# A change to a kernel

A Trainium2 kernel in raw Bass. Each change is traced through the code before it is run; then its result is given, and at the end why.

## The inputs

From the reference program:

~~~python
kernel_name = 'mk_flamingo_gated_d4_seqx_r8_5169d8'
~~~

The reference program's inputs, by name, type and shape:

~~~text
x: float32 [8, 128, 128]
ctx_1024: float32 [8, 128, 128]
g_xattn: float32 [4]
g_ffn: float32 [4]
L0_xattn_Wi_w: float32 [8, 384]
L0_xattn_Wi_b: float32 [8]
L0_xattn_Wf_w: float32 [8, 384]
L0_xattn_Wf_b: float32 [8]
L0_xattn_gn_w: float32 [128]
L0_xattn_gn_b: float32 [128]
L0_ffn_Wg: float32 [128, 8]
L0_ffn_W_in: float32 [8, 128, 512]
L0_ffn_W_out: float32 [8, 256, 128]
L1_xattn_W: float32 [128, 256]
L1_xattn_b: float32 [128]
L1_ffn_w_gate: float32 [384, 128]
L1_ffn_w_up: float32 [384, 128]
L1_ffn_w_down: float32 [128, 384]
L2_xattn_Wk1: float32 [16, 128, 8]
L2_xattn_Wv1: float32 [16, 128, 8]
L2_xattn_Wq1: float32 [16, 128, 8]
L2_xattn_Wo1: float32 [128, 128]
L2_xattn_bo1: float32 [128]
L2_xattn_Wk2: float32 [16, 128, 8]
L2_xattn_Wv2: float32 [16, 128, 8]
L2_xattn_Wq2: float32 [16, 128, 8]
L2_xattn_Wo2: float32 [128, 128]
L2_xattn_bo2: float32 [128]
L2_xattn_Wf: float32 [128, 128]
L2_xattn_bf: float32 [128]
L2_xattn_g1: float32 [128]
L2_xattn_b1: float32 [128]
L2_xattn_g2: float32 [128]
L2_xattn_b2: float32 [128]
L2_xattn_g3: float32 [128]
L2_xattn_b3: float32 [128]
L2_ffn_router_w: float32 [8, 128]
L2_ffn_w13: float32 [8, 128, 512]
L2_ffn_w2: float32 [8, 256, 128]
L3_xattn_Wq: float32 [128, 128]
L3_xattn_bq: float32 [128]
L3_xattn_Wk: float32 [128, 128]
L3_xattn_bk: float32 [128]
L3_xattn_Wv: float32 [128, 128]
L3_xattn_bv: float32 [128]
L3_xattn_Wo: float32 [128, 128]
L3_xattn_bo: float32 [128]
L3_ffn_gate_W: float32 [128, 8]
L3_ffn_W1: float32 [8, 128, 64]
L3_ffn_b1: float32 [8, 64]
L3_ffn_W2: float32 [8, 64, 128]
L3_ffn_b2: float32 [8, 128]
L3_ffn_Ws1: float32 [128, 64]
L3_ffn_bs1: float32 [64]
L3_ffn_Ws2: float32 [64, 128]
L3_ffn_bs2: float32 [128]
L3_ffn_route_scale: float32 []
~~~

## The kernel

This version passes the check below. Parts that the changes do not touch are left out, as marked.

~~~python
from contextlib import ExitStack
import concourse.bass as bass
from concourse import mybir
F32 = mybir.dt.float32
F16 = mybir.dt.float16
BF16 = mybir.dt.bfloat16
I16 = mybir.dt.int16
I32 = mybir.dt.int32
ALU = mybir.AluOpType
ACT = mybir.ActivationFunctionType
AX = mybir.AxisListType
NB = 8
P = 128
D = 128
NE = 8
F = 256
CAP = 320
I1 = 384
H0, D0 = 8, 16
HA, DA = 16, 8
SLOT0, SLOTA = 64, 32
PSUM_BANKS, BANK = 8, 512
MASKED = -1.0e30
MAGIC = 12582912.0
QMAX = 32767.0
QMAX4 = 7.0
FPS = 2
HALF = 4
CUTS = [(0, 512), (512, 1536), (1536, 2560), (2560, 3072)]
NORMS = {"x0_norm": 1e-5, "x0_group": 1e-5, "x1_norm": 1e-5, "x1_out": 1e-5, "f1_down": 1e-5, "a_wo": 1e-6,
         "b_wo": 0.25e-6, "b_f": 1e-6, "b_last": 1e-5, "x3_norm": 1e-5, "c_wo": 1e-5}
EPS = sorted(set(NORMS.values()))
NORM_OF = {"x0_z": "x0_norm", "f0_z": "x0_group", "x1_z": "x1_norm", "f1_z": "x1_out", "x2_z": "f1_down",
           "a_norm": "a_wo", "b_norm": "b_wo", "b_last": "b_f", "f2_z": "b_last", "x3_z": "x3_norm", "f3_z": "c_wo"}
Z_STAGES = ("x0_z", "f0_z", "x1_z", "f1_z", "x2_z", "f2_z", "x3_z", "f3_z")
T_STAGES = tuple(s[:2] + "_t" for s in Z_STAGES)
ATT = ["stack", "max", "again", "exp", "av", "back", "wt"]
CHAINS = {
    "n0": ["x0_norm", "x0_z", "x0_t", "x0_gate"],
    "fg": ["x0_forget"],
    "s0": ["split0"],
    "w1": ["w1"],
    "w8": ["w8_scale", "w8_units", "w8_whole", "w8_back", "w8"],
    "x0": ["x0_split", "x0_stack", "x0_score", "x0_value", "x0_back", "x0_group", "f0_z", "f0_t"],
    "r0": ["f0_route", "f0_count"],
    "rt": ["router", "scale_rows"],
# ... lines 47 to 50 left out
    "x1": ["x1_norm", "x1_z", "x1_t", "x1_out", "f1_z", "f1_t"],
    "q1": ["f1_scale"],
    "u1": ["f1_up"],
    "g1": ["f1_gate", "f1_prod", "f1_out"],
    "x2": ["f1_down", "x2_z", "x2_t", "a_kv"] + ["a_" + s for s in ATT[:-2]] + ["b_kv", "a_back", "a_wt", "a_wo", "a_norm", "b_qt", "b_q"]
          + ["b_" + s for s in ATT] + ["b_wo", "b_norm", "b_ft", "b_f", "b_last", "f2_z", "f2_t"],
    "r2": ["f2_route"],
    "f2": ["f2_up", "f2_cut", "f2_down"],
    "x3": ["x3_norm", "x3_z", "x3_t", "c_kv"] + ["c_" + s for s in ATT] + ["c_wo", "f3_z", "f3_t"],
    "r3": ["f3_route", "f3_up", "f3_gt", "f3_gate", "f3_down", "f3_back"],
}
BATCHES = [(b, b, b // HALF) for b in range(NB)]
EXPERTS = [((e, g), e, g) for g in range(FPS) for e in range(NE)]
HALVES = [(g, 0, g) for g in range(FPS)]
ITEMS = {
    "n0": BATCHES, "x0": BATCHES, "x1": BATCHES, "x2": BATCHES, "x3": BATCHES, "ck": BATCHES, "f0": EXPERTS, "f2": EXPERTS,
    "r2": HALVES, "r3": HALVES,
    "s0": [(e, e, 0) for e in range(NE)], "so": [(e, e, 0) for e in range(NE)], "s2": [(e, e, 0) for e in range(NE)],
    "w8": [(i, i, 0) for i in range(3)], "u1": [((c, g), FPS * c + g, 0) for c in range(3) for g in range(FPS)],
}
PLACE = {
    "x0_norm": [1, 2, 3, 5, 7, 9, 11, 13], "x0_z": [4, 6, 8, 10, 12, 19, 24, 25],
    "x0_t": [14, 15, 20, 21, 26, 28, 29, 32], "x0_gate": [16, 17, 22, 23, 27, 31, 33, 34],
    "x0_split": [18, 30, 38, 45, 47, 53, 59, 66], "x0_forget": [35], "split0": [41, 72, 81, 94, 95, 103, 105, 107],
    "x0_stack": [36, 37, 42, 50, 55, 61, 67, 76], "x0_score": [39, 40, 48, 54, 60, 65, 74, 82],
    "x0_value": [43, 44, 51, 57, 63, 70, 78, 85], "x0_back": [46, 52, 58, 64, 71, 79, 83, 86],
    "x0_group": [49, 56, 62, 69, 77, 84, 90, 92], "f0_z": [68, 73, 75, 80, 88, 96, 97, 98],
    "f0_t": [87, 89, 91, 93, 99, 101, 104, 106], "w1": [100],
    "f0_up": [102, 110, 115, 118, 120, 123, 127, 131, 135, 139, 144, 149, 152, 156, 165, 172], "f0_route": [108],
    "f0_cut": [109, 113, 117, 119, 122, 126, 130, 133, 137, 140, 145, 150, 154, 163, 169, 175], "f0_count": [111],
    "router": [112], "f0_down": [114, 116, 121, 124, 125, 129, 134, 138, 143, 146, 153, 161, 162, 168, 174, 181],
    "w8_scale": [128, 136, 148], "w8_units": [132, 151, 167], "w8_whole": [141, 170, 184],
    "x1_norm": [142, 155, 158, 160, 183, 185, 187, 189], "x1_z": [147, 159, 166, 171, 186, 191, 193, 201],
    "x1_t": [157, 176, 182, 197, 202, 203, 205, 210], "w8_back": [164, 173, 226],
    "x1_out": [177, 178, 188, 199, 204, 206, 214, 215], "split2": [179, 212, 218, 221, 233, 235, 243, 251],
    "f1_z": [180, 192, 208, 209, 211, 216, 219, 223], "split_out": [190, 195, 198, 220, 227, 236, 239, 265],
    "ctx_kv": [194, 245, 246, 247, 248, 249, 250, 254], "w8": [196, 224, 232],
    "f1_t": [200, 207, 213, 217, 222, 225, 228, 229], "f1_scale": [230], "f1_up": [234, 237, 238, 240, 241, 242],
    "f1_gate": [244], "scale_rows": [231], "f1_prod": [252], "f1_out": [253],
    "f1_down": [255, 256, 258, 260, 262, 266, 270, 276], "x2_z": [257, 259, 261, 264, 268, 274, 279, 295],
    "x2_t": [263, 267, 271, 273, 277, 282, 285, 311], "a_kv": [269, 272, 275, 280, 286, 287, 296, 319],
    "a_stack": [278, 281, 283, 288, 292, 303, 310, 331], "a_max": [284, 290, 293, 299, 306, 316, 327, 338],
    "a_again": [289, 294, 300, 309, 321, 326, 342, 355], "a_exp": [291, 298, 305, 314, 324, 335, 347, 362],
    "a_av": [297, 304, 313, 323, 334, 349, 363, 367], "b_kv": [301, 307, 318, 329, 339, 357, 369, 381],
    "a_back": [302, 312, 325, 336, 346, 358, 375, 383], "a_wt": [308, 317, 330, 340, 351, 370, 384, 389],
# ... lines 96 to 118 left out
def schedule():
    steps = []
    for phase, names in CHAINS.items():
        items = [item for item, _, _ in ITEMS.get(phase, [(0, 0, 0)])]
        for name in names:
            steps += [(place, name, item) for place, item in zip(PLACE[name], items)]
    return [("setup", 0)] + [(name, item) for _, name, item in sorted(steps, key=lambda step: step[0])]
UNITS = {
    "setup": ["ctx0", "ctx1", "gate_w"], "w1": ["u", "bq"], "w8": ["u"], "router": ["u"],
    "x0_forget": ["csum", "at", "m"], "x0_stack": ["qk", "am"], "x0_score": ["e0", "e1", "s0", "s1"],
    "x0_value": ["u"], "x0_back": ["u"], "f0_route": ["logit"], "f0_count": ["cum", "total"], "x1_out": ["u"], "f1_scale": ["b"],
    "f1_up": ["up", "gate"], "f1_gate": ["b"], "f1_prod": ["b"], "f1_out": ["b"], "f1_down": ["u"],
    "ctx_kv": ["u"], "b_qt": ["t"], "b_q": ["q"], "b_ft": ["t"], "b_f": ["f"], "f2_route": ["logit"],
    "f3_route": ["logit"], "f3_gt": ["gt"], "f3_up": [f"h{k}" for k in range(5)],
    "f3_gate": [f"gate{k}" for k in range(4)],
    "f3_down": ["o"], "f3_back": ["back"],
}
UNITS |= {t: ["u"] for t in T_STAGES}
UNITS |= {f + "_up": ["a0", "g0", "a1", "g1"] for f in ("f0", "f2")} | {f + "_down": ["u"] for f in ("f0", "f2")}
for _m in "abc":
    UNITS |= {_m + "_kv": [] if _m == "b" else ["qkv"], _m + "_stack": ["qk"], _m + "_max": [f"s{i}" for i in range(4)],
              _m + "_again": ["q"], _m + "_exp": [f"t{i}" for i in range(4)], _m + "_av": ["av"], _m + "_back": ["back"],
              _m + "_wt": ["t"], _m + "_wo": ["wo"]}
def psum_units(stage, item):
    if stage == "x0_gate":
        return ["gates"] if item == 0 else []
    return UNITS.get(stage, [])
WARM = {
    ("setup", 0): 9, ("x0_t", 0): 2, ("x0_t", 1): 2, ("x0_t", 2): 2, ("x0_t", 3): 2, ("x0_forget", 0): 8,
    ("x0_stack", 0): 3, ("x0_value", 0): 2, ("x0_back", 0): 1, ("x0_score", 2): 1, ("x0_back", 1): 1,
    ("x0_stack", 4): 2, ("x0_value", 3): 5, ("x0_score", 4): 2, ("x0_stack", 5): 2, ("x0_value", 4): 1,
    ("x0_value", 5): 1, ("x0_back", 4): 1, ("x0_score", 6): 2, ("x0_stack", 7): 2, ("x0_value", 6): 4,
    ("x0_score", 7): 2, ("x0_back", 6): 3, ("x0_value", 7): 3, ("x0_back", 7): 5, ("f0_t", 0): 2, ("f0_t", 2): 5,
    ("f0_t", 3): 3, ("f0_t", 5): 6, ("f0_up", (0, 0)): 1, ("f0_t", 6): 2, ("f0_t", 7): 1, ("f0_route", 0): 2,
    ("f0_up", (1, 0)): 3, ("f0_count", 0): 7, ("x1_out", 1): 2, ("f0_down", (7, 1)): 1, ("x1_t", 2): 2,
    ("x1_out", 2): 1, ("ctx_kv", 0): 2, ("w8", 0): 1, ("x1_t", 3): 1, ("x1_out", 3): 4, ("x1_t", 5): 3,
    ("x1_out", 5): 3, ("x1_t", 7): 1, ("f1_t", 2): 5, ("f1_t", 3): 1, ("f1_t", 4): 4, ("f1_t", 7): 3,
    ("f1_scale", 0): 1, ("f1_up", (0, 0)): 4, ("f1_gate", 0): 5, ("ctx_kv", 1): 6, ("ctx_kv", 4): 8,
    ("ctx_kv", 5): 5, ("ctx_kv", 6): 7, ("f1_prod", 0): 4, ("f1_out", 0): 8, ("ctx_kv", 7): 1, ("x2_t", 0): 1,
    ("a_back", 5): 2, ("a_av", 7): 1, ("b_stack", 3): 1, ("b_qt", 4): 1, ("b_q", 4): 1, ("a_wt", 7): 1,
    ("b_exp", 2): 1, ("b_max", 5): 1, ("b_ft", 0): 2, ("b_wt", 2): 2, ("b_stack", 7): 3, ("b_f", 1): 2,
    ("b_exp", 5): 2, ("b_again", 6): 1, ("b_again", 7): 1, ("b_wt", 4): 1, ("b_ft", 3): 4, ("b_wt", 5): 2,
    ("f2_t", 2): 1, ("b_back", 7): 1, ("b_ft", 4): 1, ("b_f", 4): 1, ("f2_up", (2, 0)): 1, ("b_f", 5): 1,
    ("f2_down", (5, 0)): 1, ("c_kv", 3): 3, ("c_av", 0): 1, ("x3_t", 4): 1, ("c_av", 1): 1, ("c_exp", 2): 3,
    ("c_again", 3): 2, ("c_stack", 4): 1, ("c_max", 4): 1, ("c_wt", 2): 1, ("c_exp", 4): 1, ("c_exp", 5): 1,
    ("c_back", 7): 3, ("f3_t", 6): 1, ("f3_route", 1): 3, ("f3_up", 1): 5, ("f3_gate", 1): 3,
}
class Banks:
    def __init__(self, order, psum, full, free):
        self.psum, self.full, self.free = psum, full, free
        self.place = {}
        n = 0
        for stage, item in order:
            for name in psum_units(stage, item):
                self.place[stage, item, name] = (n % PSUM_BANKS, n // PSUM_BANKS)
                n += 1
    def tile(self, *key):
        k, _ = self.place[key]
        return self.psum[:, k * BANK:(k + 1) * BANK]
    def take(self, pe, *key):
        k, turn = self.place[key]
        if turn:
            pe.wait_ge(self.free[k], turn)
        return self.psum[:, k * BANK:(k + 1) * BANK]
    def freed(self, *key):
        k, turn = self.place[key]
        return self.free[k], turn + 1
    def filled_at(self, *key):
        k, turn = self.place[key]
        return self.full[k], turn + 1
    def fill(self, ins, *key):
        ins.then_inc(self.full[self.place[key][0]], 1)
    def filled(self, eng, *key):
        k, turn = self.place[key]
        eng.wait_ge(self.full[k], turn + 1)
    def emptied(self, eng, *key):
        k, turn = self.place[key]
        eng.wait_ge(self.free[k], turn + 1)
    def get(self, eng, *key):
        self.filled(eng, *key)
        return self.tile(*key)
class Chain:
    def __init__(self, eng, own):
        self.eng, self.own, self.count, self.last = eng, own, {}, None
    def do(self, ins, sem=None):
        sem = self.own if sem is None else sem
        if isinstance(sem, tuple):
            ins.then_inc(sem[0], 1)
            self.last = sem
            return
        ins.then_inc(sem, 1)
        n = self.count[sem.name] = self.count.get(sem.name, 0) + 1
        self.last = (sem, n)
    def sync(self):
        self.eng.wait_ge(*self.last)
def bc(ap, shape):
    return ap.to_broadcast(list(shape))
def gated_stack(nc, t):
    order = schedule()
    with ExitStack() as ctx:
        def sb(name, shape, dt=F32):
            return ctx.enter_context(nc.sbuf_tensor(name, shape, dt))
        sems = {}
        def sem(name):
            if name not in sems:
                sems[name] = ctx.enter_context(nc.semaphore(name))
            return sems[name]
# ... lines 226 to 246 left out
        stage_f32 = sb("stage_f32", [P, NE * 2 * F])
        split = {"f0": sb("split0", [P, 2 * NE * 2 * F // 2]), "f2": sb("split2", [P, 2 * NE * 2 * F // 2])}
        phase = sb("phase", [P, 8192])
        work = sb("work", [P, 4096])
# ... lines 251 to 275 left out
        wif = t1f[0:2 * H0, 0:3 * D]
        late = sb("late", [P, NB * (HA * (DA + 1) + SLOTA - DA - 1)])
        w1 = late[:, 0:2 * D]
        w1T = sb("w1T", [P, 2, D])
# ... lines 280 to 317 left out
        def vec(name):
            return rows[:, vecs.index(name), :]
# ... lines 320 to 357 left out
        qs = sb("qs", [P, NB, HA, SLOTA], F16)
        ks = sb("ks", [P, NB, HA, SLOTA], F16)
# ... lines 360 to 363 left out
        mst, am, q0, k0, qk0, avT0, sq = carve(
            phase, ((NB * H0, SLOT0), F16), ((2, 8, P), F16), ((2, H0, SLOT0), F16),
            ((2, H0, SLOT0), F16), ((2, 8, P), F16), ((2, 2, P), F32), ((2, D), F32))
# ... lines 367 to 390 left out
        def col(tile, name, n=1):
            return tile[:, q_of[name]:q_of[name] + n]
        psum = ctx.enter_context(nc.psum_tensor("psum", [P, PSUM_BANKS * BANK], F32))
# ... lines 394 to 396 left out
        def turns(*stages):
            return {o: n for n, o in enumerate(o for o in order if o[0] in stages)}
# ... lines 399 to 409 left out
        def groups(tile, n):
            return tile.rearrange("p (i g) q -> p g i q", g=n)
        def as16(tile):
            return tile.bitcast(F16)
# ... lines 414 to 461 left out
        for g, _, _ in loads:
            n_loads[g] = n_loads.get(g, 0) + 16
        def loaded(eng, *groups):
            for g in groups:
                eng.wait_ge(sem("loaded_" + g), n_loads[g])
        @block.sync
        def _(sp):
            with nc.allow_non_contiguous_dma(reason="weights laid out once"):
                for g, dst, src in loads:
                    if g == "win2" and dst is win:
                        sp.wait_ge(sem("win_split"), NE)
                    if g == "win2" and dst is not win:
                        sp.wait_ge(sem("wout_split"), NE)
                    sp.dma_start(dst, src).then_inc(sem("loaded_" + g), 16)
            for b in range(NB):
                if b % HALF < 2:
                    sp.wait_ge(sem("x_final"), b // HALF + 1)
                else:
                    banks.emptied(sp, "f3_back", b // HALF, "back")
                sp.dma_start(t["out"][b], x[:, b, :]).then_inc(done, 16)
            sp.wait_ge(done, 16 * NB)
        @block.gpsimd
        def _(pool):
            ch = Chain(pool, sem("pool_step"))
            def rsqrt(col, ready):
                pool.wait_ge(*ready)
                ch.do(pool.tensor_tensor(rstd[:, col:col + 1], mv[:, col, 1:2], mhalf[:, 0:1], ALU.pow), sem("rstd_ready"))
            for stage, b in order:
                if stage == "setup":
                    ch.do(pool.memset(ident[:, :], 0.0))
                    ch.do(pool.memset(minus16[:, :], -1.0))
# ... lines 493 to 507 left out
                    ch.do(pool.affine_select(out=maskQ[:, :, :], in_=maskQ[:, :, :], compare_op=ALU.is_ge,
                                             fill=MASKED, base=0, pattern=[[0, 4], [-1, P]], channel_multiplier=1),
                          sem("const_ready"))
                elif stage == "x0_forget":
                    ch.do(pool.memset(reset[:, :, :], 1.0))
                    ch.sync()
                    ch.do(pool.memset(reset[:, :, 0:1], 0.0))
                    banks.filled(pool, "x0_forget", 0, "csum")
                    ch.do(pool.tensor_scalar(tri[:, :], tri[:, :], -1.0, None, ALU.add), sem("tri_less"))
                    for e in range(NE):
                        ch.do(pool.memset(rank[:, :, e:e + 1], float(NE - e)), sem("route_consts") if e == NE - 1 else None)
                elif stage == "x0_split":
                    if b == 0:
                        loaded(pool, "c")
                        pool.wait_ge(sem("stack_zeros"), 1)
                    cb = c[:, b, :].rearrange("p (h d) -> p h d", h=H0)
# ... lines 524 to 530 left out
                    if b == 0:
                        loaded(pool, "gn")
                        pool.wait_ge(sem("tg_ready"), 1)
                        i = vecs.index("L0_xattn_gn_w")
                        ch.do(pool.tensor_scalar(rows[:, i:i + 2, :], rows[:, i:i + 2, :], tg[:, 0:1], None, ALU.mult))
                        ch.sync()
                    pool.wait_ge(sem("x0_z"), b + 1)
                    ch.do(pool.tensor_tensor(x[:, b, :], x[:, b, :], vec("L0_xattn_gn_b"), ALU.add), sem("x_biased"))
                elif stage == "a_exp":
                    for j in range(4):
                        banks.emptied(pool, stage, b, f"t{j}")
                        o = pT[:, pt_turn["a", b] % 2, j, :, :]
                        ch.do(pool.affine_select(out=o, in_=o, compare_op=ALU.is_ge, fill=0.0, base=0,
                                                 pattern=[[0, 4], [1, P]], channel_multiplier=-1), sem("causal"))
                elif stage in ("split0", "split2"):
                    f = "f0" if stage == "split0" else "f2"
                    pool.wait_ge(sem("win_high"), (NE if f == "f2" else 0) + b + 1)
                    ch.do(pool.tensor_tensor(winl[f][:, b, :], win[:, b, :], winh[f][:, b, :], ALU.subtract),
# ... lines 549 to 565 left out
                elif stage == "scale_rows":
                    loaded(pool, "rows", "l2")
                    pool.wait_ge(sem("tg_ready"), 1)
                    for name, k in (("L2_xattn_g3", 2), ("L2_xattn_b3", 2), ("L3_xattn_bo", 3)):
# ... lines 570 to 582 left out
                elif stage in ("x2_z", "x3_z"):
                    pool.wait_ge(sem(stage), b + 1)
                    ch.do(pool.tensor_tensor(x[:, b, :], x[:, b, :], rows_of({"x2_z": "L2_xattn_b3", "x3_z": "L3_xattn_bo"}[stage]), ALU.add),
                          sem(stage + "_plus"))
                elif stage == "f3_route" and b == 0:
                    loaded(pool, "l3")
                    pool.wait_ge(sem("tg_ready"), 1)
                    ch.do(pool.tensor_tensor(bs2g[:, :], bs2[:, :], tg[:, 7:8], ALU.mult), sem("bs2g_ready"))
                    pool.wait_ge(sem("b16_high"), 1)
                    ch.do(pool.tensor_tensor(b16[:, 1, :], b32[:, :], b16[:, 0, :], ALU.subtract), sem("b16_ready"))
                elif stage == "f1_scale":
                    banks.filled(pool, "w1", 0, "u")
                    pool.wait_ge(sem("xq_ready"), 2)
                    ch.do(pool.memset(vAw[:, :, :], 0.0))
                    ch.sync()
                    ch.do(pool.memset(vA[:, :, :, DA:DA + 1], 1.0), sem("vA_ones"))
                elif stage == "x0_back":
                    pool.wait_ge(sem("hv_ready"), b + 1)
                    ch.do(pool.tensor_tensor(hr[:, b, :], hv[:, b, :], mhalf[:, :], ALU.pow), sem("hr_ready"))
                if stage in NORMS:
                    rsqrt(b, (sem("stats_ready"), norm_turn[stage, b]))
                if stage == "x0_norm" and b == HALF:
                    banks.emptied(pool, "setup", 0, "gate_w")
                    ch.do(pool.tensor_tensor(wifT[:, 1, :], wifT[:, 1, :], wifT[:, 2, :], ALU.add), sem("w_kv_ready"))
        @block.tensor
        def _(pe):
            mm_ = nc.tensor.matmul
            tr = nc.tensor.transpose
            def one(out, a, b_):
                return mm_(out, a, b_, start=True, stop=True)
            def add_bias(out, first, n=1):
                return mm_(out, minus16[:, :], bias16[:, first:first + n, :].rearrange("p i d -> p (i d)"), start=True, stop=False)
            def plus(out, a, b_):
                return mm_(out, a, b_, start=False, stop=True)
            def to_T(key, b):
                pe.wait_ge(sem(key[:2] + "_z"), b + 1)
                u = banks.take(pe, key, b, "u")
                banks.fill(tr(u[:, 0:P], z[:, b, :], ident[:, :]), key, b, "u")
            for stage, b in order:
                if stage == "setup":
                    pe.wait_ge(sem("ident_ready"), 1)
                    pe.wait_ge(sem("ident16_ready"), 2)
                for _ in range(WARM.get((stage, b), 0)):
                    u = banks.take(pe, stage, b, psum_units(stage, b)[0])
                    one(u.rearrange("p (h q) -> p h q", h=4), identb[:, :], bc(identb[:, :].unsqueeze(1), [P, 4, P]))
                if stage == "setup":
                    loaded(pe, "c")
                    for i in range(2):
                        u = banks.take(pe, "setup", 0, f"ctx{i}")
                        for j in range(4):
                            last = tr(u[:, j * P:(j + 1) * P], c[:, 4 * i + j, :], ident[:, :])
                        banks.fill(last, "setup", 0, f"ctx{i}")
                    loaded(pe, "wif")
                    u = banks.take(pe, "setup", 0, "gate_w")
                    for j in range(3):
                        last = tr(u[:, j * 2 * H0:(j + 1) * 2 * H0], wif[:, j * D:(j + 1) * D], ident[0:2 * H0, 0:2 * H0])
                    banks.fill(last, "setup", 0, "gate_w")
                elif stage == "w1":
                    loaded(pe, "l1")
                    u = banks.take(pe, stage, b, "u")
                    for j in range(2):
                        last = tr(u[:, j * D:(j + 1) * D], w1[:, j * D:(j + 1) * D], ident[:, :])
                    banks.fill(last, stage, b, "u")
                    loaded(pe, "l2")
                    u = banks.take(pe, stage, b, "bq")
                    banks.fill(one(u[0:2, 0:D], b1c[:, :], wB[:, 0, :]), stage, b, "bq")
# ... lines 649 to 654 left out
                elif stage == "router":
                    loaded(pe, "l1")
                    u = banks.take(pe, stage, b, "u")
                    banks.fill(tr(u[:, 0:NE], router[:, :], ident[0:NE, 0:NE]), stage, b, "u")
                elif stage in T_STAGES:
                    to_T(stage, b)
                elif stage == "x0_gate":
                    if b == 0:
                        u0 = banks.take(pe, "x0_gate", 0, "gates")
                        for i in range(2):
                            banks.emptied(pe, "setup", 0, f"ctx{i}")
                        pe.wait_ge(sem("w_kv_ready"), 1)
                    o = u0[:, b * 2 * H0:(b + 1) * 2 * H0]
                    mm_(o, cT[:, b, :], wifT[:, 1, :], start=True, stop=False)
                    banks.emptied(pe, "x0_t", b, "u")
                    last = mm_(o, zT[:, b, :], wifT[:, 0, :], start=False, stop=True)
                    if b == NB - 1:
                        banks.fill(last, "x0_gate", 0, "gates")
                elif stage == "x0_forget":
                    pe.wait_ge(sem("const_ready"), 1)
                    pe.wait_ge(sem("log_forget"), 1)
# ... lines 676 to 682 left out
                    banks.fill(tr(u[:, 0:NB * H0], mT[:, :], ident[0:NB * H0, 0:NB * H0]), stage, 0, "m")
                elif stage == "x0_stack":
                    if b == 0:
                        pe.wait_ge(sem("ident16_ready"), 2)
# ... lines 687 to 695 left out
                    pe.wait_ge(sem("am_ready"), 1)
                    for i, st in enumerate((ast, mst)):
                        for j in range(4):
                            h = b * H0 + 2 * j
                            o = (4 * i + j) * P
                            last = tr(u[:, o:o + P], st[:, h:h + 2, :].rearrange("p h s -> p (h s)"), ident16[:, :])
                    banks.fill(last, stage, b, "am")
                elif stage == "x0_score":
                    if b == 0:
                        pe.wait_ge(sem("ident16_ready"), 2)
                    banks.emptied(pe, "x0_stack", b, "am")
                    us = [banks.take(pe, stage, b, f"e{g}") for g in range(2)]
                    for g in range(2):
                        mm_(us[g], identb[:, :], maskT[:, :, :].rearrange("p h q -> p (h q)"), start=True, stop=False)
                    for j in range(4):
                        for g in range(2):
# ... lines 712 to 714 left out
                            if j == 3:
                                banks.fill(last, stage, b, f"e{g}")
                    banks.emptied(pe, "x0_stack", b, "qk")
                    us = [banks.take(pe, stage, b, f"s{g}") for g in range(2)]
                    for j in range(4):
                        for g in range(2):
                            r = 64 * g
                            last = one(us[g][:, j * P:(j + 1) * P], qk0[r:r + 48, b % 2, 4 + j, :], qk0[r:r + 48, b % 2, j, :])
                            if j == 3:
                                banks.fill(last, stage, b, f"s{g}")
                elif stage == "x0_value":
                    pe.wait_ge(sem("v0_ready"), b + 1)
                    u = banks.take(pe, stage, b, "u")
                    for g in range(2):
                        banks.emptied(pe, "x0_score", b, f"s{g}")
                        for j in range(4):
                            h = 2 * j + g
                            last = one(u[32 * j:32 * j + SLOTA, g * P:(g + 1) * P], v0[:, b, h * n0:h * n0 + SLOTA], dec[:, b % 2, g, j, :])
                    banks.fill(last, stage, b, "u")
                elif stage == "x0_back":
                    banks.emptied(pe, "x0_value", b, "u")
                    u = banks.take(pe, stage, b, "u")
                    for g in range(2):
                        last = tr(u[:, g * P:(g + 1) * P], avT0[:, b % 2, g, :], ident[:, :])
                    banks.fill(last, stage, b, "u")
                elif stage in ("f0_route", "f2_route", "f3_route"):
                    w = {"f0_route": wg0, "f2_route": routerT, "f3_route": wg3}[stage]
                    if stage == "f2_route" and b == 0:
                        banks.emptied(pe, "router", 0, "u")
                    if stage == "f3_route":
                        loaded(pe, "l3")
                    own = range(NB) if stage == "f0_route" else range(HALF * b, HALF * (b + 1))
                    u = banks.take(pe, stage, b, "logit")
                    for i, b_ in enumerate(own):
# ... lines 749 to 779 left out
                elif stage in ("f0_down", "f2_down"):
                    e, g = b
                    f = stage[:2]
                    n = down_turn[stage, b]
                    if e == 0 and g == 0:
                        pe.wait_ge(sem("wout_split"), (1 if f == "f0" else 2) * NE)
                    pe.wait_ge(sem("hid_low"), 2 * (n + 1))
# ... lines 787 to 980 left out
        def _(act_):
            ch = Chain(act_, sem("act_step"))
            A = nc.scalar.activation
            def heads(src):
                return src.rearrange("p (h d) -> p h d", h=HA)
            def twice(out, src, signal=None):
                ch.do(A(out, bc(src.unsqueeze(2), [P, HA, 2, DA]), ACT.Copy), signal)
            def copy_free(stage, b, name, out, view, room=None):
                u = banks.get(act_, stage, b, name)
                if room is not None:
                    act_.wait_ge(*room)
                ch.do(A(out, view(u), ACT.Copy), banks.freed(stage, b, name))
            for stage, b in order:
# ... lines 994 to 1065 left out
                elif stage == "x0_value":
                    copy_free(stage, b, "u", avT0[:, b % 2, :, :], lambda u: u[:, 0:2 * P].rearrange("p (g q) -> p g q", g=2),
                              banks.filled_at("x0_back", b - 2, "u") if b >= 2 else None)
                elif stage == "x0_back":
                    u = banks.get(act_, stage, b, "u")[:, 0:2 * P].rearrange("p (g j r) -> p g j r", g=2, j=4)
                    if b >= 2:
                        act_.wait_ge(sem("hv_ready"), b - 1)
                    ch.do(A(sq[:, b % 2, :].rearrange("p (g j d) -> p g j d", g=2, j=4), u[:, :, :, 0:D0], ACT.Square), sem("sq_ready"))
                elif stage in ("f0_route", "f2_route", "f3_route"):
                    bs = slice(0, NB) if stage == "f0_route" else slice(HALF * b, HALF * (b + 1))
                    if stage == "f3_route":
                        u = banks.get(act_, stage, b, "logit")[:, 0:HALF * NE].rearrange("p (b e) -> p b e", b=HALF)
                        ch.do(A(pr[:, bs, :], u, ACT.Exp, scale=-1.0), banks.freed(stage, b, "logit"))
                    else:
                        banks.emptied(act_, stage, b, "logit")
                        ch.do(A(pr[:, bs, :], lg[:, bs, :], ACT.Exp), sem("route_exp"))
                    if stage == "f3_route" and b == 0:
                        loaded(act_, "l3")
                        ch.do(A(b16[:, 0, :], b32[:, :], ACT.Copy), sem("b16_high"))
                elif stage == "f3_gt":
# ... lines 1086 to 1122 left out
                elif stage in ("a_kv", "b_kv", "c_kv"):
                    m = stage[0]
                    if m == "a" and b == 0:
                        act_.wait_ge(sem("stacks_filled"), 1)
                        act_.wait_ge(sem("vA_ones"), 1)
                    if m == "b":
# ... lines 1129 to 1136 left out
                    if m != "b":
                        twice(qs[:, b, :, 0:2 * DA].rearrange("p h (s d) -> p h s d", d=DA), heads(u[:, 0:D]))
                    twice(ks[:, b, :, 0:4 * DA].rearrange("p h (s d) -> p h s d", d=DA)[:, :, 0:3:2, :], heads(k_))
                    ch.do(A(vA[:, b, :, 0:DA], heads(v_), ACT.Copy), sem(m + "_kv_high"))
                elif stage == "b_q":
                    u = banks.get(act_, stage, b, "q")
                    twice(qs[:, b, :, 0:2 * DA].rearrange("p h (s d) -> p h s d", d=DA), heads(u[:, 0:D]), sem("b_q_high"))
                elif stage in ("a_stack", "b_stack", "c_stack"):
                    copy_free(stage, b, "qk", qkT[:, b, :, :], lambda u: as16(u).rearrange("p (s q) -> p s q", s=8))
# ... lines 1146 to 1149 left out
                elif stage in ("a_exp", "b_exp", "c_exp"):
                    m = stage[0]
                    n = pt_turn[m, b]
                    scale = {"a": P ** -0.5, "b": P ** -0.5, "c": DA ** -0.5}[m]
                    for j in range(4):
                        u = banks.get(act_, stage, b, f"t{j}").rearrange("p (h q) -> p h q", h=4)
                        if n >= 2 and j == 0:
                            banks.filled(act_, *pt_users[n - 2], "av")
                        ch.do(A(pT[:, n % 2, j, :, :], u, ACT.Exp, scale=scale), banks.freed(stage, b, f"t{j}"))
# ... lines 1159 to 1179 left out
        def _(dve):
            ch = Chain(dve, sem("dve_step"))
            v = nc.vector
            tt, ts, stt = v.tensor_tensor, v.tensor_scalar, v.scalar_tensor_tensor
            def free_of(*key):
                return banks.freed(*key)
            def get(stage, b, name):
                return banks.get(dve, stage, b, name)
            def norm_stats(stage, src, b):
                st_ = stats[:, EPS.index(NORMS[stage]), norm_turn[stage, b] % 2, :]
                ch.do(v.bn_stats(st_[:, 0:6], src))
                ch.sync()
                ch.do(v.bn_aggr(mv[:, b, :], st_), sem("stats_ready"))
            def normalise(stage, out, src, b, signal):
                turn = norm_turn[NORM_OF[stage], b]
                dve.wait_ge(sem("rstd_ready"), turn)
                ch.do(ts(out, src, mv[:, b, 0:1], rstd[:, b:b + 1], ALU.subtract, ALU.mult), signal)
            def affine(stage, out, src, b, tmp, gain, plus, signal):
                dve.wait_ge(sem("rstd_ready"), norm_turn[NORM_OF[stage], b])
                ch.do(stt(tmp, src, mv[:, b, 0:1], gain, ALU.subtract, ALU.mult))
                ch.sync()
                ch.do(stt(out, tmp, rstd[:, b:b + 1], plus, ALU.mult, ALU.add), signal)
            def twice(out, src, n):
                ch.do(v.tensor_copy(out, bc(src.unsqueeze(2), [P, n, 2, src.shape[-1]])))
            def low(b, src, i, signal=None):
                st = (qs, ks)[i][:, b, :, :]
                lo = 2 if i == 0 else 1
                ch.do(tt(st[:, :, lo * DA:(lo + 1) * DA], src.rearrange("p (h d) -> p h d", h=HA), st[:, :, 0:DA], ALU.subtract), signal)
            def pick(i, bs, nb):
                ch.sync()
                ch.do(v.tensor_reduce(top[:, bs, 0], eq[:, bs, :], AX.X, ALU.max))
                ch.sync()
                ch.do(tt(oh[:, i, bs, :], eq[:, bs, :], bc(top[:, bs, :], [P, nb, NE]), ALU.is_equal),
                      sem("oh_ready") if i and nb == NB else None)
            def largest(values, bs, nb):
                ch.sync()
                ch.do(v.tensor_reduce(top[:, bs, 0], values, AX.X, ALU.max))
                ch.sync()
                ch.do(tt(eq[:, bs, :], values, bc(top[:, bs, :], [P, nb, NE]), ALU.is_equal))
                ch.sync()
                ch.do(tt(eq[:, bs, :], eq[:, bs, :], rank[:, bs, :], ALU.mult))
            def second(bs, nb):
                ch.sync()
                ch.do(stt(p2[:, bs, :], oh[:, 0, bs, :], -3.0e38, pr[:, bs, :], ALU.mult, ALU.add))
                largest(p2[:, bs, :], bs, nb)
                pick(1, bs, nb)
            def global_max(stage, n):
                u = get(stage, 0, "b")[:, 0:n * P].rearrange("p (c q) -> p c q", c=n)
                ch.do(v.tensor_reduce(gmax[:, 0:n], u, AX.X, ALU.max), free_of(stage, 0, "b"))
                dve.wait_ge(*free_of(stage, 0, "b"))
            def scale_of(name, n, signal):
                s_, un, st_, iv = (col(t_, name, n) for t_ in (q_scale, q_unit, q_step, q_inv))
                ch.do(ts(s_, gmax[:, 0:n], st_[:, 0:1], 1e-12, ALU.mult, ALU.max))
                ch.sync()
                ch.do(v.reciprocal(iv, s_))
                ch.sync()
                ch.do(tt(iv, iv, un, ALU.mult), signal)
                ch.sync()
            def unit_of(name, n):
                ch.do(ts(col(q_step, name, n), col(q_unit, name, n), 1.0 / QMAX, None, ALU.mult))
            for stage, b in order:
                if stage == "setup":
                    ch.do(v.memset(ast.rearrange("p h s -> p (h s)").bitcast(F32), 0.0))
                    ch.do(v.memset(magic[:, :], MAGIC))
                    ch.do(v.memset(unmagic[:, :], -MAGIC))
                    ch.do(v.memset(stats[:, :, :, 6:8], 0.0))
                    for i, eps in enumerate(EPS):
                        ch.do(v.memset(stats[:, i, :, 8:9], eps * D))
                    ch.do(v.memset(ones[:, :], 1.0), sem("ones_ready"))
                elif stage == "x0_split":
                    if b == 0:
                        ch.do(v.memset(mst.rearrange("p h s -> p (h s)").bitcast(F32), 0.0))
                        ch.do(v.memset(q0[:, :, :, 3 * D0:SLOT0], 0.0))
                        ch.do(v.memset(k0[:, :, :, 3 * D0:SLOT0], 0.0), sem("stack_zeros"))
                        ch.sync()
                        ch.do(v.memset(ast[:, :, 3:6], 1.0))
                        ch.do(v.memset(mst[:, :, 0:3], 1.0))
                        ch.do(v.memset(qs[:, :, :, 3 * DA:4 * DA], 0.0))
                        ch.do(v.memset(ks[:, :, :, 3 * DA + 1:4 * DA], 0.0))
                        ch.do(v.memset(ks[:, :, :, 3 * DA:3 * DA + 1], 1.0), sem("stacks_filled"))
                    qq = q0[:, b % 2, :, :]
                    zb = z[:, b, :].rearrange("p (h d) -> p h d", h=H0)
                    if b >= 2:
                        banks.filled(dve, "x0_stack", b - 2, "qk")
                    dve.wait_ge(sem("x0_z"), b + 1)
                    twice(qq[:, :, 0:2 * D0].rearrange("p h (s d) -> p h s d", d=D0), zb, H0)
                    ch.sync()
                    ch.do(tt(qq[:, :, 2 * D0:3 * D0], zb, qq[:, :, 0:D0], ALU.subtract), sem("q0_ready"))
                elif stage == "w1":
                    ch.do(v.tensor_reduce(cmean[:, :], cT[:, :, :], AX.X, ALU.add))
                    ch.sync()
                    ch.do(ts(cmean[:, :], cmean[:, :], 1.0 / P, None, ALU.mult))
                    ch.sync()
                    ch.do(v.tensor_copy(cmeanB[:, :, :], bc(cmean[:, :].unsqueeze(2), [P, NB, P])), sem("cmean_ready"))
                    dve.wait_ge(sem("bias_high"), 1)
                    ch.do(stt(bias16[0:2, :, :], bias16[0:2, :, :], ident[0:2, 1:2], bias32, ALU.mult, ALU.subtract), sem("bias_ready"))
                elif stage in ("w8_scale", "w8_units", "w8_whole", "w8_back"):
                    w = wq8[:, b, :, :].rearrange("p c (n k) -> p (c n) k", k=32)
                    ch.sync()
                    if stage == "w8_scale":
                        loaded(dve, "l1")
                        ch.do(v.tensor_reduce(w8s[:, b, :], w, AX.X, ALU.max, apply_absolute_value=True))
                        ch.sync()
# ... lines 1283 to 1289 left out
                    else:
                        ch.do(tt(w, w, bc(w8s[:, b, :].unsqueeze(2), [P, 12, 32]), ALU.mult), sem("w8_ready"))
                elif stage == "x0_norm":
                    if b == 0:
                        loaded(dve, "x")
                    norm_stats(stage, x[:, b, :], b)
                elif stage in ("x1_norm", "x3_norm"):
                    norm_stats(stage, x[:, b, :], b)
                elif stage in Z_STAGES:
                    normalise(stage, z[:, b, :], x[:, b, :], b, sem(stage))
                    if stage == "f1_z":
                        ch.sync()
                        ch.do(v.tensor_reduce(part[:, 0, b:b + 1], z[:, b, :], AX.X, ALU.max, apply_absolute_value=True))
                elif stage == "x0_forget":
                    u = get("x0_gate", 0, "gates")[:, 0:2 * NB * H0].rearrange("p (b g) -> p b g", b=NB)
                    loaded(dve, "x0")
                    ch.do(tt(gi[:, :, :], u[:, :, 0:H0], bc(ifb[:, 0:H0].unsqueeze(1), [P, NB, H0]), ALU.add))
                    ch.do(tt(gf[:, :, :], u[:, :, H0:2 * H0], bc(ifb[:, H0:2 * H0].unsqueeze(1), [P, NB, H0]), ALU.add),
                          free_of("x0_gate", 0, "gates"))
                    ch.sync()
                    ch.do(stt(ga[:, :, :], gf[:, :, :], -1.0, gf[:, :, :], ALU.mult, ALU.max), sem("abs_f"))
                    dve.wait_ge(sem("softplus"), 1)
                    ch.do(stt(gf[:, :, :], gf[:, :, :], 0.0, gb[:, :, :], ALU.min, ALU.subtract), sem("log_forget"))
                    u = get(stage, 0, "csum")[:, 0:NB * H0].rearrange("p (b h) -> p b h", b=NB)
                    ch.do(v.tensor_copy(cs[:, :, :], u))
                    ch.do(tt(ga[:, :, :], gi[:, :, :], u, ALU.subtract), free_of(stage, 0, "csum"))
                    u = get(stage, 0, "at")
                    ch.do(v.tensor_copy(aT[:, :], u[0:NB * H0, 0:P]), free_of(stage, 0, "at"))
                    ch.sync()
                    ch.do(v.tensor_tensor_scan(mT[:, :], aT[:, :], aT[:, :], -3.0e38, ALU.max, ALU.max), sem("mT_ready"))
                    def rest(s2, st, o, signal):
                        ch.sync()
                        ch.do(v.tensor_copy(st[:, :, o + 1], s2))
                        ch.sync()
                        ch.do(tt(st[:, :, o + 2], s2, st[:, :, o + 1], ALU.subtract), signal)
                    s2 = ga[:, :, :].rearrange("p b h -> p (b h)")
                    ch.do(v.tensor_copy(ast[:, :, 0], s2))
                    ch.sync()
                    ch.do(tt(s2, s2, ast[:, :, 0], ALU.subtract))
                    rest(s2, ast, 0, None)
                    u = get(stage, 0, "m")[:, 0:NB * H0]
                    s2 = mm[:, :, :].rearrange("p b h -> p (b h)")
                    ch.do(ts(mst[:, :, 3], u, -1.0, None, ALU.mult))
                    ch.sync()
                    ch.do(stt(s2, u, -1.0, mst[:, :, 3], ALU.mult, ALU.subtract))
                    ch.do(tt(gb[:, :, :], cs[:, :, :], u.rearrange("p (b h) -> p b h", b=NB), ALU.add), free_of(stage, 0, "m"))
                    rest(s2, mst, 3, sem("am_ready"))
                elif stage == "x0_score":
                    for j in range(2):
                        banks.emptied(dve, stage, b, f"e{j}")
                        u = get(stage, b, f"s{j}").rearrange("p (h q) -> p h q", h=4)
                        ch.do(stt(dec[:, b % 2, j, :, :], u, D0 ** -0.5, dec[:, b % 2, j, :, :], ALU.mult, ALU.mult),
                              free_of(stage, b, f"s{j}"))
                elif stage == "x0_gate":
                    if b == NB - 1:
                        ch.do(v.tensor_reduce(cm[:, :], c[:, :, :].rearrange("p b (h d) -> p (b h) d", d=D0), AX.X, ALU.add))
                        ch.sync()
                        ch.do(ts(cm[:, :], cm[:, :], 1.0 / D0, None, ALU.mult), sem("cm_ready"))
                elif stage == "x0_back":
                    dve.wait_ge(sem("sq_ready"), b + 1)
                    u = banks.tile(stage, b, "u")[:, 0:2 * P].rearrange("p (g j r) -> p g j r", g=2, j=4)
                    n2 = nrm[:, b % 2, :].rearrange("p (g j) -> p g j", g=2)
                    if b == 0:
                        dve.wait_ge(sem("floor_ready"), 1)
                        ch.do(ts(floor[:, :, :], floor[:, :, :], 1e-6, None, ALU.add))
                        ch.sync()
                    ch.do(v.tensor_reduce(n2, u[:, :, :, D0:n0], AX.X, ALU.max, apply_absolute_value=True))
                    ch.sync()
                    ch.do(stt(n2, n2, 1e-6, floor[:, b, :].rearrange("p (j g) -> p g j", g=2), ALU.add, ALU.max))
                    ch.sync()
                    ch.do(stt(nrm[:, b % 2, :], nrm[:, b % 2, :], 1e-5, nrm[:, b % 2, :], ALU.mult, ALU.mult))
                    ch.do(v.tensor_reduce(hv[:, b, :], sq[:, b % 2, :].rearrange("p (h d) -> p h d", h=H0), AX.X, ALU.add))
                    ch.sync()
                    ch.do(stt(hv[:, b, :], hv[:, b, :], 1.0 / D0, nrm[:, b % 2, :], ALU.mult, ALU.add), sem("hv_ready"))
                elif stage == "x0_group":
                    if b == 0:
                        dve.wait_ge(sem("tg_ready"), 1)
                    u = banks.tile("x0_back", b, "u")[:, 0:2 * P].rearrange("p (g j r) -> p g j r", g=2, j=4)
                    dve.wait_ge(sem("hr_ready"), b + 1)
                    ch.do(tt(hh[:, b, :].rearrange("p (j g d) -> p g j d", g=2, d=D0), u[:, :, :, 0:D0],
                             bc(hr[:, b, :].rearrange("p (g j) -> p g j", g=2).unsqueeze(3), [P, 2, 4, D0]), ALU.mult), free_of("x0_back", b, "u"))
                    ch.sync()
                    ch.do(tt(hh[:, b, :], hh[:, b, :], vec("L0_xattn_gn_w"), ALU.mult))
# ... lines 1373 to 1377 left out
                elif stage in ("f0_route", "f2_route", "f3_route", "f0_count"):
                    nb = NB if stage[:2] == "f0" else HALF
                    bs = slice(nb * b, nb * (b + 1))
                    if stage in ("f0_route", "f2_route"):
# ... lines 1382 to 1394 left out
                    elif stage == "f3_route":
                        dve.wait_ge(sem("route_consts"), 1)
                        banks.emptied(dve, stage, b, "logit")
                        loaded(dve, "l3")
                        ch.do(ts(pr[:, bs, :], pr[:, bs, :], 1.0, None, ALU.add))
                        ch.sync()
# ... lines 1401 to 1539 left out
                elif stage in ("a_kv", "b_kv", "c_kv"):
# ... lines 1541 to 1544 left out
                    else:
                        u = banks.tile(stage, b, "qkv")
                        low(b, u[:, 0:D], 0)
                        low(b, u[:, D:2 * D] if m == "a" else ctx_kv[:, b, 2, :], 1, free_of(stage, b, "qkv"))
                elif stage == "b_q":
                    dve.wait_ge(sem("b_q_high"), b + 1)
                    low(b, banks.tile(stage, b, "q")[:, 0:D], 0, free_of(stage, b, "q"))
# ... lines 1552 to 1606 left out
_INS = ["x", "ctx_1024", "g_xattn", "g_ffn", "L0_xattn_Wi_w", "L0_xattn_Wi_b", "L0_xattn_Wf_w", "L0_xattn_Wf_b",
# ... lines 1608 to 1615 left out
def kernel(**inputs):
# ... lines 1617 to 1622 left out
    for name in _INS:
# ... lines 1624 to 1627 left out
        tensors[name] = nc.dram_tensor(f"in_{name}", a.shape, _mybir.dt.from_np(a.dtype), kind="ExternalInput").ap()
    tensors["out"] = nc.dram_tensor("out", (8, 128, 128), _mybir.dt.float32, kind="ExternalOutput").ap()
# ... lines 1630 to 1633 left out
~~~

## The check

Each version is built for the chip and then run in the instruction-level simulator with its race detector on. The run must end, and the outputs must be finite and agree with the reference within bounds. A version can fail by a data race, a semaphore race, a deadlock, NaN or inf, wrong values, a read of memory that it has not written, or a refusal by the build. The simulator fills memory that was never written with NaN and refuses most reads of bytes that still belong to an earlier tile.

## Change 1, to the kernel above

~~~diff
--- before.py
+++ after.py
@@ -69,9 +69,9 @@
     "w8": [(i, i, 0) for i in range(3)], "u1": [((c, g), FPS * c + g, 0) for c in range(3) for g in range(FPS)],
 }
 PLACE = {
-    "x0_norm": [1, 2, 3, 5, 7, 9, 11, 13], "x0_z": [4, 6, 8, 10, 12, 19, 24, 25],
-    "x0_t": [14, 15, 20, 21, 26, 28, 29, 32], "x0_gate": [16, 17, 22, 23, 27, 31, 33, 34],
-    "x0_split": [18, 30, 38, 45, 47, 53, 59, 66], "x0_forget": [35], "split0": [41, 72, 81, 94, 95, 103, 105, 107],
+    "x0_norm": [1, 2, 3, 5, 7, 9, 11, 13], "x0_z": [4, 6, 8, 10, 12, 14, 15, 16],
+    "x0_t": [17, 18, 21, 22, 25, 26, 29, 30], "x0_gate": [19, 20, 23, 24, 27, 28, 31, 32],
+    "x0_split": [33, 34, 38, 45, 47, 53, 59, 66], "x0_forget": [35], "split0": [41, 72, 81, 94, 95, 103, 105, 107],
     "x0_stack": [36, 37, 42, 50, 55, 61, 67, 76], "x0_score": [39, 40, 48, 54, 60, 65, 74, 82],
     "x0_value": [43, 44, 51, 57, 63, 70, 78, 85], "x0_back": [46, 52, 58, 64, 71, 79, 83, 86],
     "x0_group": [49, 56, 62, 69, 77, 84, 90, 92], "f0_z": [68, 73, 75, 80, 88, 96, 97, 98],
@@ -144,8 +144,8 @@
         return ["gates"] if item == 0 else []
     return UNITS.get(stage, [])
 WARM = {
-    ("setup", 0): 9, ("x0_t", 0): 2, ("x0_t", 1): 2, ("x0_t", 2): 2, ("x0_t", 3): 2, ("x0_forget", 0): 8,
-    ("x0_stack", 0): 3, ("x0_value", 0): 2, ("x0_back", 0): 1, ("x0_score", 2): 1, ("x0_back", 1): 1,
+    ("setup", 0): 9, ("x0_t", 0): 2, ("x0_t", 1): 2, ("x0_t", 2): 2, ("x0_t", 3): 2, ("x0_forget", 0): 14,
+    ("x0_stack", 0): 6, ("x0_value", 0): 2, ("x0_back", 0): 1, ("x0_score", 2): 1, ("x0_back", 1): 1,
     ("x0_stack", 4): 2, ("x0_value", 3): 5, ("x0_score", 4): 2, ("x0_stack", 5): 2, ("x0_value", 4): 1,
     ("x0_value", 5): 1, ("x0_back", 4): 1, ("x0_score", 6): 2, ("x0_stack", 7): 2, ("x0_value", 6): 4,
     ("x0_score", 7): 2, ("x0_back", 6): 3, ("x0_value", 7): 3, ("x0_back", 7): 5, ("f0_t", 0): 2, ("f0_t", 2): 5,
@@ -601,9 +601,10 @@
                     ch.do(pool.tensor_tensor(hr[:, b, :], hv[:, b, :], mhalf[:, :], ALU.pow), sem("hr_ready"))
                 if stage in NORMS:
                     rsqrt(b, (sem("stats_ready"), norm_turn[stage, b]))
-                if stage == "x0_norm" and b == HALF:
+                if stage == "x0_norm" and b == NB - 1:
                     banks.emptied(pool, "setup", 0, "gate_w")
                     ch.do(pool.tensor_tensor(wifT[:, 1, :], wifT[:, 1, :], wifT[:, 2, :], ALU.add), sem("w_kv_ready"))
+                    ch.do(pool.memset(mst.rearrange("p h s -> p (h s)").bitcast(F32), 0.0), sem("mst_zeros"))
         @block.tensor
         def _(pe):
             mm_ = nc.tensor.matmul
@@ -1248,15 +1249,12 @@
                     ch.do(v.memset(ones[:, :], 1.0), sem("ones_ready"))
                 elif stage == "x0_split":
                     if b == 0:
-                        ch.do(v.memset(mst.rearrange("p h s -> p (h s)").bitcast(F32), 0.0))
                         ch.do(v.memset(q0[:, :, :, 3 * D0:SLOT0], 0.0))
                         ch.do(v.memset(k0[:, :, :, 3 * D0:SLOT0], 0.0), sem("stack_zeros"))
                         ch.sync()
                         ch.do(v.memset(ast[:, :, 3:6], 1.0))
+                        dve.wait_ge(sem("mst_zeros"), 1)
                         ch.do(v.memset(mst[:, :, 0:3], 1.0))
-                        ch.do(v.memset(qs[:, :, :, 3 * DA:4 * DA], 0.0))
-                        ch.do(v.memset(ks[:, :, :, 3 * DA + 1:4 * DA], 0.0))
-                        ch.do(v.memset(ks[:, :, :, 3 * DA:3 * DA + 1], 1.0), sem("stacks_filled"))
                     qq = q0[:, b % 2, :, :]
                     zb = z[:, b, :].rearrange("p (h d) -> p h d", h=H0)
                     if b >= 2:
@@ -1308,6 +1306,9 @@
                           free_of("x0_gate", 0, "gates"))
                     ch.sync()
                     ch.do(stt(ga[:, :, :], gf[:, :, :], -1.0, gf[:, :, :], ALU.mult, ALU.max), sem("abs_f"))
+                    ch.do(v.memset(qs[:, :, :, 3 * DA:4 * DA], 0.0))
+                    ch.do(v.memset(ks[:, :, :, 3 * DA + 1:4 * DA], 0.0))
+                    ch.do(v.memset(ks[:, :, :, 3 * DA:3 * DA + 1], 1.0), sem("stacks_filled"))
                     dve.wait_ge(sem("softplus"), 1)
                     ch.do(stt(gf[:, :, :], gf[:, :, :], 0.0, gb[:, :, :], ALU.min, ALU.subtract), sem("log_forget"))
                     u = get(stage, 0, "csum")[:, 0:NB * H0].rearrange("p (b h) -> p b h", b=NB)
@@ -1342,6 +1343,7 @@
                               free_of(stage, b, f"s{j}"))
                 elif stage == "x0_gate":
                     if b == NB - 1:
+                        loaded(dve, "c")
                         ch.do(v.tensor_reduce(cm[:, :], c[:, :, :].rearrange("p b (h d) -> p (b h) d", d=D0), AX.X, ALU.add))
                         ch.sync()
                         ch.do(ts(cm[:, :], cm[:, :], 1.0 / D0, None, ALU.mult), sem("cm_ready"))
~~~

### Trace

1. The diff in order.
 - `PLACE`: new positions 14 to 34 for `x0_z`, `x0_t`, `x0_gate` and `x0_split` 0 and 1; this fixes every engine's program order and the bank numbering.
 - `WARM`: `("x0_forget", 0)` 8 to 14 and `("x0_stack", 0)` 3 to 6; extra matmuls into the `csum` and `qk` banks.
 - Pool: the `wifT` addition moves from `x0_norm` 4 to `x0_norm` 7, and a memset of `mst` with new semaphore `mst_zeros` follows it.
 - DVE `x0_split` 0: loses the `mst` memset and three `qs`/`ks` memsets, and gains a wait on `mst_zeros`.
 - DVE `x0_forget`: gains the `qs`/`ks` memsets with `stacks_filled`.
 - DVE `x0_gate` 7: gains `loaded(dve, "c")`.

2. Positions. The new numbers are z 14, 15, 16; t 17, 18, 21, 22, 25, 26, 29, 30; gate 19, 20, 23, 24, 27, 28, 31, 32; split 33, 34. They cover 14 to 34 once each, as the old lists did, so there are no ties. Within a stage the items still rise, so counters such as `x0_z` >= b+1 keep their meaning.

3. Banks. `Banks` numbers units in schedule order: `ctx0`, `ctx1`, `gate_w` are 0, 1, 2; `x0_t` 0 and 1 are 3, 4; `gates` (place 19) is 5; `x0_t` 2 and 3 are 6, 7; `x0_t` 4 to 7 are banks 0 to 3, turn 1; then `csum` bank 4, `at` bank 5, `m` bank 6, all turn 1. The old order also had two transposes before `gates`, so the map is identical. `at` needs `free[5]` >= 1, given by the DVE's `free_of("x0_gate", 0, "gates")`, which precedes `log_forget`. This closes.

4. Warm matmuls. Each does `banks.take(pe, stage, b, psum_units(stage, b)[0])`, so the 14 go to bank 4 after `x0_t` 1 was freed, and the 6 go to `qk`, unit 15, bank 7 turn 1, after `x0_t` 3 was freed. None increments a semaphore. The later real writes come on the same engine; the Trainium skill (PSUM) says matmuls start and complete in program order, so PSUM writes land in issue order. Operand `identb` is unchanged. Only time is spent.

5. Does the later `w_kv_ready` make a cycle? PE at place 19 waits for it. Pool gives it after `rsqrt(7)`, which needs `stats_ready` from DVE at place 13, and after `gate_w` is emptied. `gate_w` is filled by PE in setup. Its emptying lines are not printed; the passing code already waited for that event at place 7, before any `x0_t`. DVE up to place 16 waits only for `rstd_ready`, which pool gives before the new block of the same stage. `x0_z` 7 needs turn 8, issued by `rsqrt(7)` ahead of `banks.emptied`. No cycle arises.

6. What ordering leaves with the move? Formerly pool's wait on `gate_w` came at norm 4, so rstd turns 6 to 8 carried "PE has passed `loaded(pe, "c")`" to the DVE at `x0_z` 5 to 7. That covered the DVE's read `c[:, :, :]` in `x0_gate` 7. Now turn 8 is issued before the wait, so that chain is gone. Is the read of `c` a race? The added `loaded(dve, "c")` stands directly before the `tensor_reduce`, and waits for the group's full total `n_loads["c"]`. The hole is closed by that line. `x0_forget` on the DVE reads `gates`, which PE filled after `w_kv_ready`, so later DVE work regains the chain.

7. `mst` on two engines. Pool's memset zeroes 64*64 fp16, 8192 bytes per partition, as 2048 fp32 words, a legal SBUF write on GpSimd. DVE's next write is `mst[:, :, 0:3]`, now behind `dve.wait_ge(sem("mst_zeros"), 1)`; one increment, one waited value. Column 3 onward is written in `x0_forget` at place 35, later on the DVE and after the same wait. PE reads `mst` after `am_ready`, raised by the last DVE write of `rest`, which follows the ones. Could older contents of `phase` still be in use? The printed carve gives `mst` its own range; earlier users of `phase` and the body of `carve` are not printed. Pool's memset comes after DVE's place 13 and after `gate_w` is emptied, and no printed line uses that range before.

8. Wait cycle on `mst_zeros`. DVE at place 33 waits for pool's place 13 work. Pool does not need `stack_zeros` until its own `x0_split` 0 at 33, and DVE signals `stack_zeros` before waiting. It closes both ways.

9. `stack_zeros` and `ch.sync()`. The `k0` memset still carries the increment, and sync waits for it before `ast[:, :, 3:6]`. The setup zeroing of `ast` is far earlier on the DVE. Pool's write to `k0` is still behind `stack_zeros`.

10. `qs`/`ks`. They are their own `sb` tensors. The memsets now run between `abs_f` and the `softplus` wait. Does a following `ch.sync()` miss something? The next sync comes after the copy into `aT`, whose freed tuple is the last entry; no op between relied on `ch.last` being `abs_f`. `gf` was already written and synced before `ga`. `stacks_filled` still gets one increment; the printed waiter is ACT at `a_kv` 0, place 269. The first quarter and middle slots come from `twice` and `low` in `a_kv`, so all 32 columns are covered: 0:24 and 24:32 for `qs`; 0:24, 24 and 25:32 for `ks`.

11. `x0_split` after the gates. For b = 0 and 1 the DVE needs only `x0_z` 1 and 2, done. `q0` and `k0` are double slots; for b = 2 the wait on `x0_stack` 0 (place 36 before 38) stays. `x0_forget` at 35 needs `x0_gate` 7, which needs `x0_t` 7 emptied by ACT at place 30, all earlier on every engine. ACT's `x0_split` lines are not printed; both items precede 35 as before, and their inputs come at or before 34. `cm_ready` now comes earlier, at 32, from `c` alone.

12. Weighing. The riskiest new access is the DVE's read of `c` without the former chain through `rstd_ready`; `loaded(dve, "c")` closes it. The second, pool's `mst` zeros against the DVE's ones, is closed by `mst_zeros`. The bank map is unchanged and no cycle was found. The forecast is a pass, with some doubt left for lines not printed.

Verdict before the run: it passes the check (chance of passing: 86 in 100).

### Result

The version passed the check. It also gave the right result on a Trainium2 chip.

## Why change 1 passed

A near version failed with a data race:

~~~text
RaceCondition: Single-core race (core 0)
READ(c) without proper synchronization with prior op WRITE(c) that updates loaded_c to 16, but this READ only waited on loaded_c >= 0. The prior op is SDMA packets on HWDGE queue of SP (qSPDynamicHW) engines 0,1,2,3,4,5,6,7,8,9,10,11,12,13,14,15 (#1 on engine 0).
Prior Instruction I-53 :  SP DMACopy out=[dt.float32@c_set:[[1024, 128], [128, 8], [1, 128]]] in=[dt.float32@in_ctx_1024_set:[[128, 128], [16384, 8], [1, 128]]] queue=qSPDynamicHW mode=Copy oob_is_err=True cce_op=AluOpType.bypass single_packet=False ant_dge_precooked=True  update:S[loaded_c]+=16
[cut]
~~~

From that version to this one:

~~~diff
--- before.py
+++ after.py
@@ -1344,4 +1344,5 @@
                 elif stage == "x0_gate":
                     if b == NB - 1:
+                        loaded(dve, "c")
                         ch.do(v.tensor_reduce(cm[:, :], c[:, :, :].rearrange("p b (h d) -> p (b h) d", d=D0), AX.X, ALU.add))
                         ch.sync()
~~~

The weak point is the DVE's read of `c` in `x0_gate` 7. The rule comes from the message: a read of DMA-written bytes must be ordered after that DMA's completion, here by its full increment, 16 on `loaded_c`, through the reader's own wait or a chain of waits.

Before change 1 the DVE had no wait of its own. Pool waited for `gate_w` after `rsqrt(4)`. PE fills `gate_w` after `loaded(pe, "c")`, so the later `rstd_ready` turns, which `x0_z` 5 to 7 await, carried the order to the DVE.

The change moves that wait behind `rsqrt(7)`. No `rstd_ready` turn of `x0_norm` now carries it, and `mst_zeros`, which would, is awaited only at place 33, after `x0_gate` 7 at place 32. The added `loaded(dve, "c")` replaces the lost order.

The near version differs by that line alone. Its message says the read "only waited on loaded_c >= 0" against the SP load of `c`. The part shown does not name the reader; the missing line, the only difference, guards the `tensor_reduce` into `cm`, the DVE's printed read of `c` directly after it.

The new `mst` memset on Pool is ordered before the DVE's ones by `mst_zeros`.

The trace in hindsight. The forecast was right. Step 6 decided it: it found the lost `rstd_ready` chain and the line that replaces it.

Step 5, "waits only for rstd_ready", is false: the DVE also runs `loaded(dve, "x")` at `x0_norm` 0 and `ch.sync()` in `norm_stats`. No cycle follows.

Step 11, "needs only x0_z 1 and 2", is false: b = 0 also waits for `mst_zeros`, as step 8 says.

Step 7, "Column 3 onward is written in `x0_forget`", is too wide: the printed lines write columns 3 to 5 of `mst` there, and the later columns keep Pool's zeros. `am_ready` still follows `mst_zeros`, so PE's read is ordered.

Left-out lines or guesses: who empties `gate_w` (5), earlier users of `phase` (7), Pool's write to `k0` (9), "emptied by ACT" and ACT's `x0_split` (11). The simulator's pass settles these doubts for the checker; on the chip only a right result is known.

To carry over. When a wait moves later on one engine, list which other engines' reads it ordered indirectly through later semaphore increments, and check that each such read of DMA-loaded data still has a wait of its own or another chain.
